# A change to a kernel

A Trainium2 kernel in raw Bass. Each change is traced through the code before it is run; then its result is given, and at the end why.

## The inputs

From the reference program:

~~~python
kernel_name = 'mk_conv_preact_d2_conv_nchw1024_r2_dc38d5'
_drawn_inputs = setup_inputs
def setup_inputs(seed: int=0):
    np.random.seed(seed)
    _w = jnp.asarray
    def _rec_inputs():
        import jax
        import jax.numpy as jnp
        _gk = jax.random.key(seed)
        x = -0.000125 + 0.9999 * jax.random.normal(jax.random.fold_in(_gk, 1), (8, 512, 32, 32), jnp.float32)
        return x
    x = _rec_inputs()
    def _L0_conv_setup():
        import jax, jax.numpy as jnp
        import numpy as np
        CS = 5
        PAD = CS // 2
        EPS = 1e-12
        key = jax.random.key(seed)
        k1, k2, k3 = jax.random.split(key, 3)
        B, C, H, W = (8, 512, 32, 32)
        OC, INC = (512, C + CS * CS)
        feature = jax.random.normal(k1, (B, C, H, W), dtype=jnp.float32)
        conv_w = jax.random.normal(k2, (OC, INC), dtype=jnp.float32) * 0.02
        conv_b = jax.random.normal(k3, (OC,), dtype=jnp.float32) * 0.02
        return {'feature': feature, 'conv_w': conv_w, 'conv_b': conv_b}
    _L0_conv_all = _L0_conv_setup()
    _L0_conv_in = {k: v for k, v in _L0_conv_all.items() if k in ('conv_w', 'conv_b')}
    del _L0_conv_all
    def _L1_conv_setup():
        import jax, jax.numpy as jnp
        import numpy as np
        K = 5
        PAD = K // 2
        EPS = 1e-12
        key = jax.random.key(seed)
        k1, k2, k3 = jax.random.split(key, 3)
        b, c, h, w = (8, 512, 32, 32)
        out_ch = 512
        feature = jax.random.normal(k1, (b, c, h, w), dtype=jnp.float32)
        conv_w = jax.random.normal(k2, (out_ch, c + K * K), dtype=jnp.float32) * 0.02
        conv_b = jax.random.normal(k3, (out_ch,), dtype=jnp.float32) * 0.02
        return {'feature': feature, 'conv_w': conv_w, 'conv_b': conv_b}
    _L1_conv_all = _L1_conv_setup()
    _L1_conv_in = {k: v for k, v in _L1_conv_all.items() if k in ('conv_w', 'conv_b')}
    del _L1_conv_all
    return {'x': x, 'L0_conv_conv_w': _L0_conv_in['conv_w'], 'L0_conv_conv_b': _L0_conv_in['conv_b'], 'L1_conv_conv_w': _L1_conv_in['conv_w'], 'L1_conv_conv_b': _L1_conv_in['conv_b']}
def setup_inputs(seed=0):
    import zlib
    import numpy as np
    out = dict(_drawn_inputs(seed))
    spreads = {}
    factors = {'L0_conv_conv_b': 4.569, 'L1_conv_conv_b': 4.788}
    for name, (base, spread) in spreads.items():
        noise = np.random.default_rng([zlib.crc32(name.encode()), seed]).standard_normal(out[name].shape)
        drawn = base * np.exp(spread * noise) if base else spread * noise
        out[name] = jnp.asarray(drawn.astype(out[name].dtype))
    for name, factor in factors.items():
        out[name] = (out[name] * factor).astype(out[name].dtype)
    return out
~~~

## The kernel

This version passes the check below.

~~~python
from contextlib import ExitStack
import concourse.bass as bass
from concourse import mybir
ALU = mybir.AluOpType
ACT = mybir.ActivationFunctionType
AX = mybir.AxisListType
F32 = mybir.dt.float32
F16 = mybir.dt.float16
I32 = mybir.dt.int32
P = 128
HALF = 512
BATCHES, LAYERS = 8, 2
UNITS = BATCHES * LAYERS
LEAD = 2
RING = 4
V_SCALE = 256.0
W_SCALE = 1024.0
def unit_layer(u):
    if u <= LEAD:
        return 0
    return 1 if u % 2 or u > UNITS - LEAD - 2 else 0
def unit_batch(u):
    if u <= LEAD:
        return u
    if unit_layer(u) == 0:
        return (u + LEAD) // 2
    return (u - LEAD - 1) // 2 if u < UNITS - LEAD else u - BATCHES
ORDER = [(unit_layer(u), unit_batch(u)) for u in range(UNITS)]
assert sorted(ORDER) == [(l, b) for l in range(LAYERS) for b in range(BATCHES)]
FIRST_LOOPED, PERIOD, TRIPS = 3, 4, 2
LAST_LOOPED = FIRST_LOOPED + PERIOD * TRIPS - 1
for _k in range(FIRST_LOOPED - 1, FIRST_LOOPED + PERIOD + 1):
    for _i in range(TRIPS):
        assert unit_layer(_k + PERIOD * _i) == unit_layer(_k)
        assert unit_batch(_k + PERIOD * _i) == unit_batch(_k) + _i * PERIOD // 2
def build(nc, x, w0, b0, w1, b1, out):
    B, C, HI, WI = x.shape
    PIX = HI * WI
    KT = C // P
    CI = w0.shape[1]
    S = 5
    R = S // 2
    NS = S * S
    GROUP = C // 32
    ROWS = P // WI
    BLOCKS = PIX // P
    BAND = (ROWS + 2 * R) * WI
    PAIRS = BLOCKS // 2
    REACH = 2 * R * WI + S
    CENTRE = R * WI + R
    SPAN = HALF // WI
    PW = WI + 2 * R
    PSZ = PW * (HI + 2 * R)
    BACK = 64
    NROWS = BACK + NS + 1
    MIR = (HI - 1) * PW + WI
    GPAD = 64
    GSZ = GPAD + BLOCKS * P * BAND + GPAD
    GROUPS = 2 * KT
    BN = 6
    assert (B, UNITS) == (BATCHES, B * LAYERS) and BAND * 2 == HALF
    weights = (w0, w1)
    biases = (b0, b1)
    x_v = x.rearrange("b (t p) h w -> b p t (h w)", p=P)
    out_v = out.rearrange("b (t p) h w -> b p t (h w)", p=P)
    ctx = ExitStack()
    with ctx:
        def sb(name, shape, dt):
            return ctx.enter_context(nc.sbuf_tensor(name, shape, dt))
        def ps(name, shape, dt):
            return ctx.enter_context(nc.psum_tensor(name, shape, dt))
        def sem(name):
            return ctx.enter_context(nc.semaphore(name))
        band_dram = nc.dram_tensor("band_dram", (2, GSZ), F32)
        rows_dram = nc.dram_tensor("rows_dram", (2, (NS + 1) * PSZ), F32)
        xs = sb("xs", [P, RING, KT, PIX], F32)
        opnd = sb("opnd", [P, RING, 2, KT, PIX], F16)
        wh = sb("wh", [P, LAYERS, KT, C], F16)
        whh = sb("whh", [P, LAYERS, KT, C], F16)
        wl = sb("wl", [P, LAYERS, KT, C], F16)
        wvol = sb("wvol", [P, LAYERS, C], F16)
        vol = sb("vol", [P, PIX], F16)
        v2 = sb("v2", [P, 2, PIX], F32)
        band = sb("band", [P, PAIRS, HALF], F32)
        skew = sb("skew", [P, BLOCKS, REACH], F32)
        nbr = sb("nbr", [P, BLOCKS, NROWS], F32)
        rows = sb("rows", [NROWS, PSZ], F32)
        mirror = sb("mirror", [NS, HI * PW], F32)
        rn_far = sb("rn_far", [NS, HI * PW], F32)
        rn_own = sb("rn_own", [NS, HI * PW], F32)
        corr = sb("corr", [NS, PIX], F32)
        act_out = sb("act_out", [P, 2, HALF], F32)
        ident = sb("ident", [P, P], F32)
        avg = sb("avg", [P, P], F32)
        stats = sb("stats", [P, KT, 2, BN], F32)
        mv = sb("mv", [P, KT, 2], F32)
        gmv = sb("gmv", [P, KT, 2], F32)
        gvar = sb("gvar", [P, KT], F32)
        gstd = sb("gstd", [P, KT], F32)
        grs = sb("grs", [P, KT], F32)
        gtmp = sb("gtmp", [P, KT], F32)
        affine = sb("affine", [P, 2, 2, KT], F32)
        nsq = sb("nsq", [P, BLOCKS], F32)
        nrm = sb("nrm", [P, BLOCKS], F32)
        rn0 = sb("rn0", [P, BLOCKS], F32)
        rtmp = sb("rtmp", [P, BLOCKS], F32)
        rn = sb("rn", [P, BLOCKS], F32)
        carrier = sb("carrier", [P, 16], F32)
        wmax = sb("wmax", [P, LAYERS, KT], F32)
        wup = sb("wup", [P, LAYERS, KT], F32)
        wdown = sb("wdown", [P, LAYERS, KT], F32)
        bias = sb("bias", [P, LAYERS, KT], F32)
        w_raw = [opnd[:, RING - LAYERS + l, :, :, :].rearrange("p a t n -> p (a t n)").bitcast(F32)
                 [:, 0:KT * CI].rearrange("p (t n) -> p t n", t=KT) for l in range(LAYERS)]
        conv_ps = ps("conv_ps", [P, 4, HALF], F32)
        gram_ps = ps("gram_ps", [P, 2, HALF], F32)
        turn_ps = ps("turn_ps", [P, 2, HALF], F32)
        const_step = sem("const_step")
        pads_out = sem("pads_out")
        w_in = [sem(f"w_in{l}") for l in range(LAYERS)]
        x_in = [[sem(f"x_in{q}_{t}") for t in range(KT)] for q in range(2)]
        x_out = [sem(f"x_out{t}") for t in range(KT)]
        w_step = sem("w_step")
        w_turned = sem("w_turned")
        w_high = sem("w_high")
        w_half = sem("w_half")
        w_low = sem("w_low")
        bn_step = sem("bn_step")
        group_avg = sem("group_avg")
        gn_step = sem("gn_step")
        gn_root = sem("gn_root")
        high = sem("high")
        twice = sem("twice")
        low = sem("low")
        gram = sem("gram")
        band_sb = sem("band_sb")
        band_out = sem("band_out")
        skew_in = sem("skew_in")
        rn_step = sem("rn_step")
        rn_root = sem("rn_root")
        turned = sem("turned")
        rows_v = sem("rows_v")
        rows_a = sem("rows_a")
        rows_out = sem("rows_out")
        mirror_in = sem("mirror_in")
        corr_step = sem("corr_step")
        vol_high = sem("vol_high")
        vol_low = sem("vol_low")
        conv = sem("conv")
        relu = sem("relu")
        x_sum = sem("x_sum")
        CONSTS = 11
        BN_STEPS = KT + KT + 2
        GN_STEPS = 11
        RN_STEPS = 8
        CORR_STEPS = 3
        W_STEPS = 6
        W_HIGHS = KT + 2
        W_LOWS = KT + 1
        def wait(eng, s, value):
            if not isinstance(value, int) or value > 0:
                eng.wait_ge(s, value)
        def ring_slot(b):
            return b % RING
        def slots(eng, step):
            for k in range(-1, FIRST_LOOPED):
                step(k, k, 0)
            with eng.Fori(0, TRIPS) as i:
                for k0 in range(FIRST_LOOPED, FIRST_LOOPED + PERIOD):
                    step(k0 + PERIOD * i, k0, i)
            for k in range(LAST_LOOPED + 1, UNITS + 1):
                step(k, k, 0)
        def valid(u):
            return 0 <= u < UNITS
        def w_turned_at(l, n):
            return conv_ps[:, n, :] if l == 0 and n < KT else gram_ps[:, n % 2, :]
        NORM_AT = lambda k0: 6 if k0 == 0 else 2
        TURN_AT = lambda k0: 6 if k0 == 0 else 4
        HOLD = 1
        W_AT = 3
        block = ctx.enter_context(nc.Block())
        @block.sync
        def _(sp):
            def load(b, slot, q):
                for t in range(KT):
                    sp.dma_start(xs[:, slot, t, :], x_v[b, :, t, :]).then_inc(x_in[q][t], 16)
            def load_weights(l):
                sp.dma_start(w_raw[l], weights[l].rearrange("(t p) c -> p t c", p=P)).then_inc(w_in[l], 16)
                with nc.allow_non_contiguous_dma(reason="512 bias values, once"):
                    sp.dma_start(bias[:, l, :], biases[l].rearrange("(t p) -> p t", p=P)).then_inc(w_in[l], 16)
            load(0, 0, 0)
            load(1, 1, 1)
            for l in range(LAYERS):
                load_weights(l)
            sp.wait_ge(const_step, CONSTS)
            for q in range(2):
                sp.dma_start(band_dram[q:q + 1, 0:GPAD], rows[0:1, 0:GPAD]).then_inc(pads_out, 16)
                sp.dma_start(band_dram[q:q + 1, GSZ - GPAD:GSZ], rows[0:1, 0:GPAD]).then_inc(pads_out, 16)
            sp.wait_ge(pads_out, 64)
            sp.wait_ge(bn_step, BN_STEPS)
            load(2, 2, 0)
            def tile_out(k, k0, i, t):
                b = unit_batch(k0 - 1) + 2 * i
                sp.wait_ge(x_sum, GROUPS * (k - 1) + 2 * t + 2)
                sp.dma_start(out_v[b, :, t, :], xs[:, ring_slot(b), t, :]).then_inc(x_out[t], 16)
            def tile_in(k, k0, i, t):
                b_0 = unit_batch(k0 - 1)
                b = b_0 + 2 * i
                if b_0 + RING < BATCHES:
                    sp.wait_ge(x_out[t], 16 * (b + 1))
                    sp.dma_start(xs[:, ring_slot(b), t, :], x_v[b + RING, :, t, :]).then_inc(x_in[b_0 % 2][t], 16)
            def band_through_dram(k, q):
                for p in range(PAIRS):
                    sp.wait_ge(band_sb, PAIRS * k + p + 1)
                    dst = bass.AP(band_dram, q * GSZ + GPAD + 2 * p * P * BAND,
                                  [[BAND, P], [P * BAND, 2], [1, BAND]])
                    sp.dma_start(dst, band[:, p, :].rearrange("p (a n) -> p a n", a=2)).then_inc(band_out, 16)
                sp.wait_ge(band_out, 16 * PAIRS * (k + 1))
                src = bass.AP(band_dram, q * GSZ + GPAD - R, [[BAND + 1, P], [P * BAND, BLOCKS], [1, REACH]])
                sp.dma_start(skew[:, :, :], src).then_inc(skew_in, 16)
            def rows_to_dram(k, q):
                sp.wait_ge(rows_v, k + 1)
                sp.wait_ge(rows_a, k + 1)
                sp.dma_start(rows_dram[q:q + 1, :].rearrange("a (s n) -> (a s) n", s=NS + 1),
                             rows[BACK:NROWS, :]).then_inc(rows_out, 16)
            def views_from_dram(k, q):
                sp.wait_ge(rows_out, 16 * (k + 1))
                base = q * (NS + 1) * PSZ
                sp.dma_start(mirror[:, 0:MIR],
                             bass.AP(rows_dram, base, [[S * PSZ + 1, S], [PSZ + PW, S], [1, MIR]])
                             ).then_inc(mirror_in, 16)
                sp.dma_start(rn_far[:, 0:MIR],
                             bass.AP(rows_dram, base + NS * PSZ, [[1, S], [PW, S], [1, MIR]])
                             ).then_inc(mirror_in, 16)
                sp.dma_start(rn_own[:, 0:MIR],
                             bass.AP(rows_dram, base + NS * PSZ + R * PW + R, [[0, NS], [1, MIR]])
                             ).then_inc(mirror_in, 16)
            def step(k, k0, i):
                finished = valid(k0 - 1) and unit_layer(k0 - 1) == 1
                if valid(k0):
                    band_through_dram(k, k0 % 2)
                if k0 == 0:
                    sp.wait_ge(bn_step, 2 * BN_STEPS)
                    load(3, 3, 1)
                if finished:
                    tile_out(k, k0, i, 0)
                    tile_in(k, k0, i, 0)
                    tile_out(k, k0, i, 1)
                if valid(k0):
                    rows_to_dram(k, k0 % 2)
                if finished:
                    tile_in(k, k0, i, 1)
                if valid(k0):
                    views_from_dram(k, k0 % 2)
                if finished:
                    for t in range(2, KT):
                        tile_out(k, k0, i, t)
                        tile_in(k, k0, i, t)
            slots(sp, step)
            for t in range(KT):
                sp.wait_ge(x_out[t], 16 * BATCHES)
        @block.gpsimd
        def _(pool):
            pool.memset(ident[:, :], 0.0).then_inc(const_step, 1)
            pool.memset(avg[:, :], 1.0 / GROUP).then_inc(const_step, 1)
            pool.wait_ge(const_step, 2)
            pool.affine_select(out=ident[:, :], in_=ident[:, :], compare_op=ALU.not_equal, fill=1.0, base=0,
                               pattern=[[-1, P]], channel_multiplier=1).then_inc(const_step, 1)
            avg_v = avg[:, :].rearrange("p (g c) -> p g c", c=GROUP)
            pool.affine_select(out=avg_v, in_=avg_v, compare_op=ALU.is_ge, fill=0.0, base=0,
                               pattern=[[-GROUP, P // GROUP], [0, GROUP]], channel_multiplier=1
                               ).then_inc(const_step, 1)
            pool.wait_ge(const_step, 4)
            pool.affine_select(out=avg_v, in_=avg_v, compare_op=ALU.is_ge, fill=0.0, base=GROUP - 1,
                               pattern=[[GROUP, P // GROUP], [0, GROUP]], channel_multiplier=-1
                               ).then_inc(const_step, 1)
            pool.memset(rows[:, :], 0.0).then_inc(const_step, 1)
            pool.memset(band[:, 0, 0:R * WI], 0.0).then_inc(const_step, 1)
            pool.memset(band[:, PAIRS - 1, HALF - R * WI:HALF], 0.0).then_inc(const_step, 1)
            pool.memset(vol[:, :], 0.0).then_inc(const_step, 1)
            pool.memset(wvol[:, :, :], 0.0).then_inc(const_step, 1)
            pool.memset(nbr[:, :, NS:BACK], 0.0).then_inc(const_step, 1)
            def half_weights(l):
                for t in range(KT):
                    pool.wait_ge(w_high, W_HIGHS * l + t + 1)
                    pool.tensor_scalar(whh[:, l, t, :], wh[:, l, t, :], 0.5, 1.0, ALU.mult, ALU.mult
                                       ).then_inc(w_half, 1)
            def correlation(k):
                own = rows[0:NS, :].rearrange("s (h w) -> s h w", w=PW)[:, R:R + HI, R:R + WI]
                mir, far, near = (a[:, :].rearrange("s (h w) -> s h w", w=PW)[:, :, 0:WI]
                                  for a in (mirror, rn_far, rn_own))
                dst = corr[:, :].rearrange("s (h w) -> s h w", w=WI)
                pool.wait_ge(mirror_in, 48 * (k + 1))
                pool.wait_ge(rows_v, k + 1)
                pool.wait_ge(rows_a, k + 1)
                pool.tensor_tensor(mir, mir, near, ALU.mult).then_inc(corr_step, 1)
                wait(pool, vol_low, k)
                wait(pool, vol_high, 2 * k)
                pool.tensor_tensor(dst, own, far, ALU.mult).then_inc(corr_step, 1)
                pool.wait_ge(corr_step, CORR_STEPS * k + 2)
                pool.tensor_tensor(dst, dst, mir, ALU.add).then_inc(corr_step, 1)
            def step(k, k0, i):
                if k0 < LAYERS and valid(k0):
                    half_weights(k0)
                if valid(k0):
                    correlation(k)
            slots(pool, step)
        @block.tensor
        def _(pe):
            pe.wait_ge(const_step, CONSTS)
            def average(u):
                pe.wait_ge(bn_step, BN_STEPS * (u + 1))
                wait(pe, rows_v, u - 1)
                pe.matmul(turn_ps[:, 0, 0:2 * KT], avg[:, :], mv[:, :, :].rearrange("p t s -> p (t s)"),
                          start=True, stop=True).then_inc(group_avg, 1)
            def turn_weights(l, n):
                pe.wait_ge(w_step, W_STEPS * (l + 1))
                bank = w_turned_at(l, n)
                if n == KT or n < 2:
                    pe.wait_ge(band_sb, PAIRS * (l + 1))
                if l == 1 and n >= 2:
                    pe.wait_ge(w_low, W_LOWS + n - 1)
                for m in range(KT):
                    cols = slice(n * P, (n + 1) * P) if n < KT else slice(C, CI)
                    last = pe.transpose(bank[0:cols.stop - cols.start, m * P:(m + 1) * P],
                                        w_raw[l][:, m, cols], ident[:, :])
                last.then_inc(w_turned, 1)
            def channels(u, slot, l, g):
                m, n = g // 2, g % 2
                wait(pe, relu, GROUPS * u + g - 3)
                for t in range(KT):
                    for w, part in ((wh, 0), (wl, 0), (whh, 1)):
                        pe.matmul(conv_ps[:, g % 4, :], w[:, l, t, m * P:(m + 1) * P],
                                  opnd[:, slot, part, t, n * HALF:(n + 1) * HALF],
                                  start=(t == 0 and w is wh), stop=False)
            def volume(l, g):
                m, n = g // 2, g % 2
                pe.matmul(conv_ps[:, g % 4, :], wvol[0:96, l, m * P:(m + 1) * P],
                          vol[0:96, n * HALF:(n + 1) * HALF], start=False, stop=True).then_inc(conv, 1)
            def step(k, k0, i):
                if valid(k0):
                    slot = k0 % RING
                    pe.wait_ge(high, KT * (k + 1))
                    pe.wait_ge(low, KT * (k + 1))
                    if k0 in (1, 2):
                        pe.wait_ge(w_low, W_LOWS * k0)
                    for p in range(PAIRS):
                        wait(pe, band_sb, PAIRS * k + p - 1)
                        for j in range(2 * p, 2 * p + 2):
                            r0 = max(ROWS * j - R, 0)
                            r1 = min(ROWS * (j + 1) + R, HI)
                            at = (j % 2) * BAND + (r0 - (ROWS * j - R)) * WI
                            for t in range(KT):
                                for part in range(2):
                                    last = pe.matmul(gram_ps[:, p % 2, at:at + (r1 - r0) * WI],
                                                     opnd[:, slot, 0, t, j * P:(j + 1) * P],
                                                     opnd[:, slot, part, t, r0 * WI:r1 * WI],
                                                     start=(t == 0 and part == 0),
                                                     stop=(t == KT - 1 and part == 1))
                        last.then_inc(gram, 1)
                u0 = k0 - 1
                if valid(u0):
                    u = k - 1
                    l = unit_layer(u0)
                    slot = u0 % RING
                for g in range(GROUPS):
                    if valid(k0 + 1) and g == 2:
                        average(k + 1)
                    if k0 == 0 and g == 3:
                        for n in range(KT + 1):
                            turn_weights(0, n)
                    if k0 == 1 and g >= W_AT:
                        turn_weights(1, g - W_AT)
                    if valid(k0) and g == TURN_AT(k0):
                        pe.wait_ge(rn_step, RN_STEPS * (k + 1))
                        if valid(k0 + 1):
                            pe.wait_ge(gn_step, GN_STEPS * (k + 1) + 1)
                        for j in range(BLOCKS):
                            last = pe.transpose(turn_ps[0:NROWS, j * P // HALF, j * P % HALF:j * P % HALF + P],
                                                nbr[:, j, :], ident[:, :])
                        last.then_inc(turned, 1)
                    if not valid(u0):
                        continue
                    if u0 in (0, LEAD + 1) and g == 0:
                        pe.wait_ge(w_half, KT * (l + 1))
                        pe.wait_ge(w_low, W_LOWS * (l + 1))
                    channels(u, slot, l, g)
                    hold = 3 if u0 in (0, UNITS - 1) else HOLD
                    if g == hold:
                        pe.wait_ge(vol_high, 2 * (u + 1))
                        pe.wait_ge(vol_low, u + 1)
                        for h in range(hold):
                            volume(l, h)
                    if g >= hold:
                        volume(l, g)
            slots(pe, step)
        @block.scalar
        def _(act):
            act.wait_ge(const_step, CONSTS)
            act.activation(carrier[:, 8:9], ident[:, 0:1], ACT.Sqrt)
            def high_weights(l, n):
                act.wait_ge(w_turned, (KT + 1) * l + n + 1)
                if n < KT:
                    act.activation(wh[:, l, n, :], w_turned_at(l, n), ACT.Copy).then_inc(w_high, 1)
                    return
                for at in (0, 32):
                    act.activation(wvol[at:at + NS, l, :], w_turned_at(l, n)[0:NS, :], ACT.Copy
                                   ).then_inc(w_high, 1)
            def norm_tile(u, u0, i, t):
                xt = xs[:, ring_slot(unit_batch(u0) + 2 * i), t, :]
                act.activation(opnd[:, u0 % RING, 0, t, :], xt, ACT.Identity, bias=affine[:, 0, 1, t:t + 1],
                               scale=affine[:, 0, 0, t:t + 1]).then_inc(high, 1)
            def volume_high(u):
                act.wait_ge(corr_step, CORR_STEPS * (u + 1))
                wait(act, conv, GROUPS * u)
                for at in (0, 64):
                    act.activation(vol[at:at + NS, :], corr[:, :], ACT.Copy, scale=V_SCALE / 2
                                   ).then_inc(vol_high, 1)
            def step(k, k0, i):
                u0, u = k0 - 1, k - 1
                for p in range(PAIRS):
                    if valid(k0):
                        act.wait_ge(gram, PAIRS * k + p + 1)
                        if p == 0:
                            wait(act, band_out, 16 * PAIRS * k)
                        a = R * WI if p == 0 else 0
                        z = HALF - (R * WI if p == PAIRS - 1 else 0)
                        act.activation(band[:, p, a:z], gram_ps[:, p % 2, a:z], ACT.Copy).then_inc(band_sb, 1)
                if valid(u0):
                    volume_high(u)
                for g in range(GROUPS):
                    if g == 2 and valid(k0 + 1):
                        act.wait_ge(gn_step, GN_STEPS * (k + 1) + 4)
                        act.activation(gstd[:, :], gvar[:, :], ACT.Sqrt).then_inc(gn_root, 1)
                    if g == NORM_AT(k0) and valid(k0):
                        act.wait_ge(rn_step, RN_STEPS * k + 1)
                        act.activation(nrm[:, :], nsq[:, :], ACT.Sqrt).then_inc(rn_root, 1)
                    if 2 <= g < 2 + KT and valid(k0 + 1):
                        if g == 2:
                            act.wait_ge(gn_step, GN_STEPS * (k + 2))
                        if k0 in (1, 2):
                            act.wait_ge(w_turned, (KT + 1) * k0)
                        norm_tile(k + 1, k0 + 1, i, g - 2)
                    if k0 == 0 and g == 7:
                        for n in range(KT + 1):
                            high_weights(0, n)
                    if k0 == 1 and g >= W_AT:
                        high_weights(1, g - W_AT)
                    if g == TURN_AT(k0) and valid(k0):
                        act.wait_ge(turned, k + 1)
                        wait(act, rows_out, 16 * k)
                        wait(act, corr_step, CORR_STEPS * k)
                        inner = rows[:, :].rearrange("s (h w) -> s h w", w=PW)[:, R + SPAN:R + 2 * SPAN, R:R + WI]
                        act.activation(inner, turn_ps[0:NROWS, 1, :].rearrange("s (h w) -> s h w", w=WI),
                                       ACT.Copy).then_inc(rows_a, 1)
                    if valid(u0):
                        l = unit_layer(u0)
                        m = g // 2
                        act.wait_ge(conv, GROUPS * u + g + 1)
                        wait(act, x_sum, GROUPS * u + g - 1)
                        act.activation(act_out[:, g % 2, :], conv_ps[:, g % 4, :], ACT.Relu,
                                       bias=bias[:, l, m:m + 1], scale=wdown[:, l, m:m + 1]).then_inc(relu, 1)
            slots(act, step)
        @block.vector
        def _(dve):
            dve.wait_ge(const_step, CONSTS)
            def carry_dve(at):
                dve.memset(carrier[:, at:at + 1], 0.0)
            def unit_stats(k, k0, i):
                u, u0 = k + 1, k0 + 1
                b_0 = unit_batch(u0)
                slot = ring_slot(b_0 + 2 * i)
                base = BN_STEPS * u
                if unit_layer(u0) == 1:
                    wait(dve, x_sum, GROUPS * (u - 2))
                    if not isinstance(u, int):
                        carry_dve(KT)
                for t in range(KT):
                    if unit_layer(u0) == 0:
                        dve.wait_ge(x_in[b_0 % 2][t], 16 * (b_0 // 2 + 1 + i))
                        if not isinstance(u, int):
                            carry_dve(t)
                    for h in range(2):
                        last = dve.bn_stats(stats[:, t, h, :], xs[:, slot, t, h * HALF:(h + 1) * HALF])
                    last.then_inc(bn_step, 1)
                if k0 >= 0:
                    dve.wait_ge(group_avg, u)
                wait(dve, bn_step, base + KT)
                if not isinstance(u, int):
                    carry_dve(KT + 1)
                for t in range(KT):
                    dve.bn_aggr(mv[:, t, :], stats[:, t, :, :].rearrange("p h s -> p (h s)")).then_inc(bn_step, 1)
                dve.wait_ge(bn_step, base + 2 * KT)
                dve.tensor_tensor(gtmp[:, :], mv[:, :, 0], mv[:, :, 0], ALU.mult).then_inc(bn_step, 1)
                dve.wait_ge(bn_step, base + 2 * KT + 1)
                dve.tensor_tensor(mv[:, :, 1], mv[:, :, 1], gtmp[:, :], ALU.add).then_inc(bn_step, 1)
                if valid(k0 - 1):
                    volume_low(k)
            def unit_affine(k, k0):
                u = k + 1
                base = GN_STEPS * u
                dve.wait_ge(group_avg, u + 1)
                dve.tensor_copy(gmv[:, :, :].rearrange("p t s -> p (t s)"), turn_ps[:, 0, 0:2 * KT]
                                ).then_inc(gn_step, 1)
                dve.wait_ge(gn_step, base + 1)
                dve.tensor_tensor(gtmp[:, :], gmv[:, :, 0], gmv[:, :, 0], ALU.mult).then_inc(gn_step, 1)
                dve.wait_ge(gn_step, base + 2)
                dve.tensor_tensor(gvar[:, :], gmv[:, :, 1], gtmp[:, :], ALU.subtract).then_inc(gn_step, 1)
                dve.wait_ge(gn_step, base + 3)
                dve.tensor_scalar(gvar[:, :], gvar[:, :], 0.0, 1e-5, ALU.max, ALU.add).then_inc(gn_step, 1)
                dve.wait_ge(gn_root, u + 1)
                dve.reciprocal(grs[:, :], gstd[:, :]).then_inc(gn_step, 1)
                dve.wait_ge(gn_step, base + 5)
                dve.tensor_tensor(gtmp[:, :], grs[:, :], grs[:, :], ALU.mult).then_inc(gn_step, 1)
                dve.wait_ge(gn_step, base + 6)
                dve.tensor_tensor(gtmp[:, :], gtmp[:, :], gvar[:, :], ALU.mult).then_inc(gn_step, 1)
                dve.wait_ge(gn_step, base + 7)
                dve.tensor_scalar(gtmp[:, :], gtmp[:, :], -0.5, 1.5, ALU.mult, ALU.add).then_inc(gn_step, 1)
                dve.wait_ge(gn_step, base + 8)
                wait(dve, high, KT * u)
                dve.scalar_tensor_tensor(out=affine[:, 0, 0, :], in0=grs[:, :], scalar=V_SCALE, in1=gtmp[:, :],
                                         op0=ALU.mult, op1=ALU.mult).then_inc(gn_step, 1)
                dve.wait_ge(gn_step, base + 9)
                dve.scalar_tensor_tensor(out=affine[:, 0, 1, :], in0=gmv[:, :, 0], scalar=-1.0,
                                         in1=affine[:, 0, 0, :], op0=ALU.mult, op1=ALU.mult).then_inc(gn_step, 1)
                dve.wait_ge(gn_step, base + 10)
                dve.tensor_scalar(affine[:, 1, :, :], affine[:, 0, :, :], 2.0, None, ALU.mult).then_inc(gn_step, 1)
            def low_tile(k, k0, i, t):
                u, slot = k + 1, (k0 + 1) % RING
                dve.wait_ge(gn_step, GN_STEPS * (k + 2))
                wait(dve, low, KT * u + t - 1)
                dve.tensor_scalar(v2[:, t % 2, :], xs[:, ring_slot(unit_batch(k0 + 1) + 2 * i), t, :],
                                  affine[:, 1, 0, t:t + 1], affine[:, 1, 1, t:t + 1], ALU.mult, ALU.add
                                  ).then_inc(twice, 1)
                dve.wait_ge(high, KT * u + t + 1)
                dve.wait_ge(twice, KT * u + t + 1)
                dve.scalar_tensor_tensor(out=opnd[:, slot, 1, t, :], in0=opnd[:, slot, 0, t, :], scalar=-2.0,
                                         in1=v2[:, t % 2, :], op0=ALU.mult, op1=ALU.add).then_inc(low, 1)
            def volume_low(k):
                u = k - 1
                dve.wait_ge(vol_high, 2 * u + 1)
                dve.scalar_tensor_tensor(out=vol[32:32 + NS, :], in0=corr[:, :], scalar=V_SCALE / 2,
                                         in1=vol[0:NS, :], op0=ALU.mult, op1=ALU.subtract).then_inc(vol_low, 1)
            def norms(k):
                base = RN_STEPS * k
                dve.wait_ge(skew_in, 16 * (k + 1))
                dve.tensor_scalar(nsq[:, :], skew[:, :, CENTRE], (V_SCALE * 1e-12) ** 2, None, ALU.max
                                  ).then_inc(rn_step, 1)
            def neighbours(k):
                base = RN_STEPS * k
                dve.wait_ge(rn_root, k + 1)
                dve.reciprocal(rn0[:, :], nrm[:, :]).then_inc(rn_step, 1)
                dve.wait_ge(rn_step, base + 2)
                dve.tensor_tensor(rtmp[:, :], rn0[:, :], rn0[:, :], ALU.mult).then_inc(rn_step, 1)
                dve.wait_ge(rn_step, base + 3)
                dve.tensor_tensor(rtmp[:, :], rtmp[:, :], nsq[:, :], ALU.mult).then_inc(rn_step, 1)
                dve.wait_ge(rn_step, base + 4)
                dve.tensor_scalar(rtmp[:, :], rtmp[:, :], -0.5, 1.5, ALU.mult, ALU.add).then_inc(rn_step, 1)
                dve.wait_ge(rn_step, base + 5)
                wait(dve, turned, k)
                dve.tensor_tensor(nbr[:, :, NROWS - 1], rn0[:, :], rtmp[:, :], ALU.mult).then_inc(rn_step, 1)
                dve.wait_ge(rn_step, base + 6)
                sk, n = skew[:, :, :], nbr[:, :, :]
                scale = bass.AP(n.tensor, n.offset + NROWS - 1, [list(n.ap[0]), [NROWS, BLOCKS], [0, S], [0, S]])
                for at, first, step_ in ((0, 0, 1), (BACK, REACH - 1, -1)):
                    src = bass.AP(sk.tensor, sk.offset + first,
                                  [list(sk.ap[0]), [REACH, BLOCKS], [step_, S], [step_ * WI, S]])
                    dst = bass.AP(n.tensor, n.offset + at, [list(n.ap[0]), [NROWS, BLOCKS], [S, S], [1, S]])
                    dve.tensor_tensor(dst, src, scale, ALU.mult).then_inc(rn_step, 1)
            def scale_weights(l):
                base = W_STEPS * l
                dve.wait_ge(w_in[l], 32)
                dve.tensor_reduce(wmax[:, l, :], w_raw[l], AX.X, ALU.max, apply_absolute_value=True
                                  ).then_inc(w_step, 1)
                dve.wait_ge(w_step, base + 1)
                dve.tensor_scalar(wmax[:, l, :], wmax[:, l, :], 2.0 ** -100, 2.0 ** 100, ALU.max, ALU.min
                                  ).then_inc(w_step, 1)
                dve.wait_ge(w_step, base + 2)
                bits = wmax[:, l, :].bitcast(I32)
                dve.tensor_scalar(bits, bits, 0x7F800000, None, ALU.bitwise_and).then_inc(w_step, 1)
                dve.wait_ge(w_step, base + 3)
                dve.reciprocal(wup[:, l, :], wmax[:, l, :]).then_inc(w_step, 1)
                dve.tensor_scalar(wdown[:, l, :], wmax[:, l, :], 1.0 / (W_SCALE * V_SCALE), None, ALU.mult
                                  ).then_inc(w_step, 1)
                dve.wait_ge(w_step, base + 4)
                for m in range(KT):
                    last = dve.tensor_scalar(w_raw[l][:, m, :], w_raw[l][:, m, :], wup[:, l, m:m + 1], W_SCALE,
                                             ALU.mult, ALU.mult)
                last.then_inc(w_step, 1)
            def low_weights(l, n):
                if n < KT:
                    dve.wait_ge(w_high, W_HIGHS * l + n + 1)
                    dve.tensor_tensor(wl[:, l, n, :], w_turned_at(l, n), wh[:, l, n, :], ALU.subtract
                                      ).then_inc(w_low, 1)
                    return
                dve.wait_ge(w_high, W_HIGHS * (l + 1))
                dve.tensor_tensor(wvol[64:64 + NS, l, :], w_turned_at(l, n)[0:NS, :], wvol[0:NS, l, :],
                                  ALU.subtract).then_inc(w_low, 1)
            def step(k, k0, i):
                u0, u = k0 - 1, k - 1
                if valid(k0 + 1):
                    unit_stats(k, k0, i)
                elif valid(u0):
                    volume_low(k)
                if k0 == 0:
                    scale_weights(0)
                for g in range(GROUPS):
                    if g == 2 and valid(k0 + 1):
                        unit_affine(k, k0)
                    if g == NORM_AT(k0) and valid(k0):
                        norms(k)
                        neighbours(k)
                    if 2 <= g < 2 + KT and valid(k0 + 1):
                        low_tile(k, k0, i, g - 2)
                    if k0 == 0 and g == 7:
                        for n in range(KT + 1):
                            low_weights(0, n)
                        scale_weights(1)
                    if k0 == 1 and g >= W_AT:
                        low_weights(1, g - W_AT)
                    if g == TURN_AT(k0) and valid(k0):
                        dve.wait_ge(turned, k + 1)
                        wait(dve, corr_step, CORR_STEPS * k)
                        wait(dve, rows_out, 16 * k)
                        inner = rows[:, :].rearrange("s (h w) -> s h w", w=PW)[:, R:R + SPAN, R:R + WI]
                        dve.tensor_copy(inner, turn_ps[0:NROWS, 0, :].rearrange("s (h w) -> s h w", w=WI)
                                        ).then_inc(rows_v, 1)
                    if valid(u0):
                        m, n = g // 2, g % 2
                        xt = xs[:, ring_slot(unit_batch(u0) + 2 * i), m, n * HALF:(n + 1) * HALF]
                        dve.wait_ge(relu, GROUPS * u + g + 1)
                        dve.tensor_tensor(xt, xt, act_out[:, g % 2, :], ALU.add).then_inc(x_sum, 1)
            slots(dve, step)
_INS = ['x', 'L0_conv_conv_w', 'L0_conv_conv_b', 'L1_conv_conv_w', 'L1_conv_conv_b']
def kernel(**inputs):
    import numpy as _np
    import concourse.bacc as _bacc
    from concourse import mybir as _mybir
    from concourse.bass_utils import run_bass_kernel_spmd as _run
    nc = _bacc.Bacc("TRN2", target_bir_lowering=False, num_devices=1)
    arrays, args = {}, []
    for name in _INS:
        a = _np.ascontiguousarray(inputs[name])
        arrays[f"in_{name}_dram"] = a
        args.append(nc.dram_tensor(f"in_{name}_dram", a.shape, _mybir.dt.from_np(a.dtype), kind="ExternalInput").ap())
    x = arrays["in_x_dram"]
    out = nc.dram_tensor("out_0_dram", x.shape, _mybir.dt.from_np(x.dtype), kind="ExternalOutput").ap()
    build(nc, *args, out)
    r = _run(nc, [arrays], core_ids=[0])
    return r.results[0]["out_0_dram"]
~~~

## The check

Each version is built for the chip and then run in the instruction-level simulator with its race detector on. The run must end, and the outputs must be finite and agree with the reference within bounds. A version can fail by a data race, a semaphore race, a deadlock, NaN or inf, wrong values, a read of memory that it has not written, or a refusal by the build. The simulator fills memory that was never written with NaN and refuses most reads of bytes that still belong to an earlier tile. The race detector takes semaphore waits and drains, with what follows from them, as order. Queue order serves between TensorE's matmuls and transposes, except in the row-tile case below; on another engine it does not order a compute instruction's write after an earlier compute instruction's read, whatever the distance. It also counts as data races, when nothing orders them, two engines on one PSUM bank and 32-partition quadrant, reads included; two matmuls from different row tiles of one tiling mode into one bank and quadrant; and two Pool instructions in which different Q7 cores both read or both write the same 16 partitions, the cores being counted from each operand's start partition. A wait on an engine's compute instruction covers its earlier compute instructions. Most reads of SBUF or PSUM bytes last written under another tensor's name are refused, padding included.

## Change 1, to the kernel above

~~~diff
--- before.py
+++ after.py
@@ -121,6 +121,7 @@
         x_in = [[sem(f"x_in{q}_{t}") for t in range(KT)] for q in range(2)]
         x_out = [sem(f"x_out{t}") for t in range(KT)]
         w_step = sem("w_step")
+        w_scaled = sem("w_scaled")
         w_turned = sem("w_turned")
         w_high = sem("w_high")
         w_half = sem("w_half")
@@ -154,7 +155,7 @@
         GN_STEPS = 11
         RN_STEPS = 8
         CORR_STEPS = 3
-        W_STEPS = 6
+        W_STEPS = 5
         W_HIGHS = KT + 2
         W_LOWS = KT + 1
         def wait(eng, s, value):
@@ -174,8 +175,9 @@
             return 0 <= u < UNITS
         def w_turned_at(l, n):
             return conv_ps[:, n, :] if l == 0 and n < KT else gram_ps[:, n % 2, :]
-        NORM_AT = lambda k0: 6 if k0 == 0 else 2
-        TURN_AT = lambda k0: 6 if k0 == 0 else 4
+        FIRST_AT = lambda k0: 0 if k0 == 1 else 2
+        NORM_AT = lambda k0: {0: 4, 1: 1}.get(k0, 2)
+        TURN_AT = lambda k0: 5 if k0 == 0 else 4
         HOLD = 1
         W_AT = 3
         block = ctx.enter_context(nc.Block())
@@ -255,6 +257,7 @@
                 if finished:
                     for t in range(2, KT):
                         tile_out(k, k0, i, t)
+                    for t in range(2, KT):
                         tile_in(k, k0, i, t)
             slots(sp, step)
             for t in range(KT):
@@ -280,6 +283,12 @@
             pool.memset(vol[:, :], 0.0).then_inc(const_step, 1)
             pool.memset(wvol[:, :, :], 0.0).then_inc(const_step, 1)
             pool.memset(nbr[:, :, NS:BACK], 0.0).then_inc(const_step, 1)
+            def scaled_weights(l):
+                pool.wait_ge(w_step, W_STEPS * (l + 1))
+                for m in range(KT):
+                    last = pool.tensor_scalar(w_raw[l][:, m, :], w_raw[l][:, m, :], wup[:, l, m:m + 1], W_SCALE,
+                                              ALU.mult, ALU.mult)
+                last.then_inc(w_scaled, 1)
             def half_weights(l):
                 for t in range(KT):
                     pool.wait_ge(w_high, W_HIGHS * l + t + 1)
@@ -300,10 +309,14 @@
                 pool.wait_ge(corr_step, CORR_STEPS * k + 2)
                 pool.tensor_tensor(dst, dst, mir, ALU.add).then_inc(corr_step, 1)
             def step(k, k0, i):
-                if k0 < LAYERS and valid(k0):
-                    half_weights(k0)
+                if k0 == 0:
+                    scaled_weights(0)
+                    half_weights(0)
                 if valid(k0):
                     correlation(k)
+                if k0 == 0:
+                    scaled_weights(1)
+                    half_weights(1)
             slots(pool, step)
         @block.tensor
         def _(pe):
@@ -314,7 +327,7 @@
                 pe.matmul(turn_ps[:, 0, 0:2 * KT], avg[:, :], mv[:, :, :].rearrange("p t s -> p (t s)"),
                           start=True, stop=True).then_inc(group_avg, 1)
             def turn_weights(l, n):
-                pe.wait_ge(w_step, W_STEPS * (l + 1))
+                pe.wait_ge(w_scaled, l + 1)
                 bank = w_turned_at(l, n)
                 if n == KT or n < 2:
                     pe.wait_ge(band_sb, PAIRS * (l + 1))
@@ -364,7 +377,7 @@
                     l = unit_layer(u0)
                     slot = u0 % RING
                 for g in range(GROUPS):
-                    if valid(k0 + 1) and g == 2:
+                    if valid(k0 + 1) and g == (1 if k0 == 1 else 2):
                         average(k + 1)
                     if k0 == 0 and g == 3:
                         for n in range(KT + 1):
@@ -429,18 +442,19 @@
                 if valid(u0):
                     volume_high(u)
                 for g in range(GROUPS):
-                    if g == 2 and valid(k0 + 1):
+                    if g == FIRST_AT(k0) and valid(k0 + 1):
                         act.wait_ge(gn_step, GN_STEPS * (k + 1) + 4)
                         act.activation(gstd[:, :], gvar[:, :], ACT.Sqrt).then_inc(gn_root, 1)
                     if g == NORM_AT(k0) and valid(k0):
                         act.wait_ge(rn_step, RN_STEPS * k + 1)
                         act.activation(nrm[:, :], nsq[:, :], ACT.Sqrt).then_inc(rn_root, 1)
-                    if 2 <= g < 2 + KT and valid(k0 + 1):
-                        if g == 2:
+                    t = g - FIRST_AT(k0)
+                    if 0 <= t < KT and valid(k0 + 1):
+                        if t == 0:
                             act.wait_ge(gn_step, GN_STEPS * (k + 2))
                         if k0 in (1, 2):
                             act.wait_ge(w_turned, (KT + 1) * k0)
-                        norm_tile(k + 1, k0 + 1, i, g - 2)
+                        norm_tile(k + 1, k0 + 1, i, t)
                     if k0 == 0 and g == 7:
                         for n in range(KT + 1):
                             high_weights(0, n)
@@ -567,6 +581,13 @@
                                   [list(sk.ap[0]), [REACH, BLOCKS], [step_, S], [step_ * WI, S]])
                     dst = bass.AP(n.tensor, n.offset + at, [list(n.ap[0]), [NROWS, BLOCKS], [S, S], [1, S]])
                     dve.tensor_tensor(dst, src, scale, ALU.mult).then_inc(rn_step, 1)
+            def first_rows(k):
+                dve.wait_ge(turned, k + 1)
+                wait(dve, corr_step, CORR_STEPS * k)
+                wait(dve, rows_out, 16 * k)
+                inner = rows[:, :].rearrange("s (h w) -> s h w", w=PW)[:, R:R + SPAN, R:R + WI]
+                dve.tensor_copy(inner, turn_ps[0:NROWS, 0, :].rearrange("s (h w) -> s h w", w=WI)
+                                ).then_inc(rows_v, 1)
             def scale_weights(l):
                 base = W_STEPS * l
                 dve.wait_ge(w_in[l], 32)
@@ -583,10 +604,6 @@
                 dve.tensor_scalar(wdown[:, l, :], wmax[:, l, :], 1.0 / (W_SCALE * V_SCALE), None, ALU.mult
                                   ).then_inc(w_step, 1)
                 dve.wait_ge(w_step, base + 4)
-                for m in range(KT):
-                    last = dve.tensor_scalar(w_raw[l][:, m, :], w_raw[l][:, m, :], wup[:, l, m:m + 1], W_SCALE,
-                                             ALU.mult, ALU.mult)
-                last.then_inc(w_step, 1)
             def low_weights(l, n):
                 if n < KT:
                     dve.wait_ge(w_high, W_HIGHS * l + n + 1)
@@ -605,26 +622,24 @@
                 if k0 == 0:
                     scale_weights(0)
                 for g in range(GROUPS):
-                    if g == 2 and valid(k0 + 1):
+                    if g == FIRST_AT(k0) and valid(k0 + 1):
                         unit_affine(k, k0)
                     if g == NORM_AT(k0) and valid(k0):
                         norms(k)
                         neighbours(k)
-                    if 2 <= g < 2 + KT and valid(k0 + 1):
-                        low_tile(k, k0, i, g - 2)
+                    if k0 == 0 and g == TURN_AT(k0):
+                        first_rows(k)
+                    t = g - FIRST_AT(k0)
+                    if 0 <= t < KT and valid(k0 + 1):
+                        low_tile(k, k0, i, t)
                     if k0 == 0 and g == 7:
                         for n in range(KT + 1):
                             low_weights(0, n)
                         scale_weights(1)
                     if k0 == 1 and g >= W_AT:
                         low_weights(1, g - W_AT)
-                    if g == TURN_AT(k0) and valid(k0):
-                        dve.wait_ge(turned, k + 1)
-                        wait(dve, corr_step, CORR_STEPS * k)
-                        wait(dve, rows_out, 16 * k)
-                        inner = rows[:, :].rearrange("s (h w) -> s h w", w=PW)[:, R:R + SPAN, R:R + WI]
-                        dve.tensor_copy(inner, turn_ps[0:NROWS, 0, :].rearrange("s (h w) -> s h w", w=WI)
-                                        ).then_inc(rows_v, 1)
+                    if k0 != 0 and g == TURN_AT(k0) and valid(k0):
+                        first_rows(k)
                     if valid(u0):
                         m, n = g // 2, g % 2
                         xt = xs[:, ring_slot(unit_batch(u0) + 2 * i), m, n * HALF:(n + 1) * HALF]
~~~

### Trace

1. Hunks in diff order.
 - New semaphore `w_scaled`; `W_STEPS` goes from 6 to 5.
 - `FIRST_AT` is new (0 at k0=1, else 2). `NORM_AT` becomes 4, 1, 2 for k0=0, 1, other. `TURN_AT(0)` becomes 5.
 - Sync: in the finished tail, both `tile_out` (t=2,3) precede both `tile_in`.
 - Pool: `scaled_weights(l)` writes `w_raw[l]` in place, and the step order around `correlation(0)` changes.
 - PE: `turn_weights` waits on `w_scaled`; at k0=1 `average` moves to g=1.
 - ACT and DVE: group-norm work and `norm_tile`/`low_tile` follow `FIRST_AT`. `first_rows` is factored out and comes before `low_tile` at k0=0.
 - DVE: the scaling loop leaves `scale_weights`.

2. Count of `w_step`. Remaining increments: reduce, clamp, bitwise_and, reciprocal, `wdown`, which is 5 per layer. For l=0 the inner waits are 1, 2, 3, 4; for l=1, base=5, they are 6, 7, 8, 9. Pool waits 5 and then 10, so reduce (a reader of `w_raw`) and the `wup` writer are both finished. Only DVE increments this semaphore, in order. The leftover `wait_ge(w_step, base + 4)` is met by the reciprocal and holds nothing further. `W_STEPS` has no use left other than these.

3. Is the Pool operation legal and its data written? It takes SBUF fp32 in and out, the pointer scalar `wup[:, l, m:m + 1]` and an immediate, with no PSUM operand. All operands start at partition 0, so each Q7 core stays on its own 16 partitions. The four instructions touch disjoint columns, and `last.then_inc(w_scaled, 1)` covers the earlier three. The DMA fill reaches Pool through DVE's `w_in[l]` wait and then `w_step`. `w_raw` is a bitcast view of `opnd`, so the tensor name does not change. The factors are powers of two, so the values are the same as before.

4. Later writers of `w_raw`. `w_raw[0]` is slot 2, written by `norm_tile` for unit 2 at k0=1, now from g=0. ACT waits `w_turned >= 5` there, which is after PE's five reads, which are after `w_scaled >= 1`. DVE's `low_tile` follows through `high`. Slot 3 is written at k0=2 after `w_turned >= 10`. Both Pool writes are therefore ordered before the overwrite.
 `wdown` for ACT: its Relu waits on `conv`; PE had waited `w_low`, a later DVE instruction than `wdown`. Covered.

5. Can Pool's order stall step 0? Pool waits w_step 5 (DVE before its g loop), scales, then `half_weights(0)` waits w_high 1..4. ACT gives these at g=7 after PE's `turn_weights(0)` at g=3, which needs `w_scaled` 1 and `band_sb` 4.
 - PE g=5 waits rn_step 8 and gn_step 12. DVE does `unit_affine(1)` at g=2, then `norms`/`neighbours` at g=4 with ACT's `nrm` also at g=4, ahead of `norm_tile` t=2 there.
 - DVE g=5: `first_rows(0)` waits `turned >= 1`, which PE gives without needing `low_tile` t=3. ACT does `norm_tile` t=3 and then its half of `rows`.
 - `correlation(0)` waits mirror_in 48, from Sync's step 0 after both halves of `rows`. Then `scaled_weights(1)` waits w_step 10, from DVE at g=7.
 No cycle appears.

6. Step k=1 is the tightest: DVE at g=0 now waits `group_avg >= 3`, while PE issues `average(2)` only at g=1. Before that PE has gram(1) (w_low 5) and `channels(0, ...)` at g=0, needing w_half 4 and w_low 5, with relu target -3. Then `average(2)` waits bn_step 30, met in DVE's `unit_stats`, and rows_v 1, from step 0. `unit_stats` ends with `volume_low(1)`, waiting vol_high 1; ACT's `volume_high(0)` needs corr_step 3, which comes before Pool's scaled(1). So `average(2)` runs.
 - ACT g=0: waits gn_step 26, root, waits 33, `norm_tile` t=0, then conv 1. DVE g=0: affine, `low_tile` t=0, then relu 1.
 - conv 1 comes from PE g=3 (hold=3). On the way PE does channels 1 and 2, then `turn_weights(1,0)`: w_scaled 2 and band_sb 8, neither depending on k=1's DVE loop. Then vol_high 2 and vol_low 1. conv reaches 4.
 - ACT g=0 finishes relu 1 and DVE x_sum 1. At g=1 DVE's `norms` gives rn_step 9, ACT gives rn_root 2, and `neighbours` brings rn_step to 16.
 - PE g=4 waits rn_step 16 and gn_step 23: both are reached with only conv 1 consumed. Its channels wait relu 1.
 - g=3: ACT's `high_weights(1,0)` waits w_turned 6, DVE subtracts, w_low 6; PE g=5 `turn_weights(1,2)` waits exactly 6. Then 7 at g=6 and 8 at g=7 follow.
 - Pool's `half_weights(1)` ends after ACT g=6; `correlation(1)` is first needed at step 2. No deadlock.

7. PSUM bank `turn_ps` 0. `average(2)` must follow DVE's copy in `first_rows(0)`: rows_v 1. It must also follow DVE's copy of unit 1's averages: bn_step 30 is later on DVE. Transposes at k=1 follow the copy of unit 2's averages by gn_step 23. Bank 1: ACT's read at k=0 gives rows_a 1, then corr_step 3, then vol_high 2, which PE waited at g=3, before g=4. Closed. For `gram_ps`, `turn_weights(1, 0)` and `(1, 1)` wait band_sb 8; later ones wait the DVE readers through `w_low`, themselves after ACT's `w_high`.

8. Shared scratch after the move to g=0.
 - `gtmp`: the mv addition reading it is bn_step 30, and DVE's wait on group_avg 3 follows PE's wait on that value.
 - `affine`: `wait(dve, high, KT * u)` is 8; DVE's own earlier reads were covered by `twice`.
 - `v2[0]`: low 7 covers t=2 of unit 1.
 - `nsq`: DVE rewrites it at k=1 g=1 after rn_root 1 and its own rn_step waits. ACT rewrites `nrm` after rn_step 9, past the reciprocal.
 - `nbr`: waits `turned >= 1`.
 - `skew`: its k=1 DMA follows band_sb of k=1, from gram(1), issued after PE waited rn_step 8. For k=2, PE's rn_step 16 wait at g=4 does the same.
 - `rows`: `first_rows(1)` keeps corr_step 3 and rows_out 16.

9. Sync tail. At k=4 (unit 3, b=0), `tile_out` t=2 waits x_sum 30 and t=3 waits 32; then the loads wait x_out[2], x_out[3] at 16. x_sum 32 comes from DVE's g=7 of step 4, whose inputs were loaded earlier. In the loop the same form holds with b+2i; at the end `b_0 + RING < BATCHES` is false for the final units and no load is issued. Each `x_in[q][t]` still gets its DMAs in the former order. The views were already queued before this tail.

10. Other trips: for k0=-1 and k0≥2, `FIRST_AT` is 2, `NORM_AT` 2 and `TURN_AT` 4, the old values. DVE order at g=4 is also unchanged: `low_tile`, then `first_rows`. `t` in both steps is a Python integer.

11. Weighing. No fault was met. The riskiest new access is Pool's in-place write of `w_raw`, against PE's reads and ACT's reuse of the slot; `pe.wait_ge(w_scaled, l + 1)` with `act.wait_ge(w_turned, (KT + 1) * k0)` closes it. The g=0/g=1 offset at k0=1 also closes, since `average(2)` needs nothing from DVE's g=0. The forecast is a pass.

Verdict before the run: it passes the check (chance of passing: 90 in 100).

### Result

The version passed the check.

## Why change 1 passed

A near version deadlocked:

~~~text
DeadlockException: Deadlock detected!
simulate(): machine quiescent with 20 timeline(s) still parked — deadlock:
  core 0 I-1005: parked on SemWait { wait: SyncWait { sync_type: semaphore, id: 133, ant_name: Some("rn_step"), wait_mode: sem_ge_imm, wait_value: Some(16), wait_reg: None }, receive_overhead_ns: 12 }
  core 0 I-108: parked on SemWait { wait: SyncWait { sync_type: semaphore, id: 136, ant_name: Some("rows_v"), wait_mode: sem_ge_imm, wait_value: Some(2), wait_reg: None }, receive_overhead_ns: 0 }
[cut]
~~~

From that version to this one:

~~~diff
--- before.py
+++ after.py
@@ -178,5 +178,5 @@
         FIRST_AT = lambda k0: 0 if k0 == 1 else 2
         NORM_AT = lambda k0: {0: 4, 1: 1}.get(k0, 2)
-        TURN_AT = lambda k0: {0: 5, 1: 3}.get(k0, 4)
+        TURN_AT = lambda k0: 5 if k0 == 0 else 4
         HOLD = 1
         W_AT = 3
~~~

The tightest place is step k=1, where PE's transposes wait on DVE's `neighbours` while DVE waits on PE's convolution.

For unit 0 `hold` is 3, so PE's first `conv` increments come at g=3, after that trip's turn check. DVE at g=0 ends with `dve.wait_ge(relu, GROUPS * u + g + 1)`, which is relu 1. ACT gives relu 1 only after conv 1. DVE runs `norms` and `neighbours` at g=1, past that wait.

`TURN_AT = lambda k0: 5 if k0 == 0 else 4` puts PE's wait for rn_step 16 at g=4. By then g=3 has issued conv 1 to 4, so relu 1 comes, DVE passes g=0 and rn_step reaches 16.

The near version has `{0: 5, 1: 3}`. PE waits for rn_step 16 at g=3, ahead of the first `volume`. No conv, no relu 1, no `neighbours`: a cycle. Its message shows a wait for rn_step 16, which is `RN_STEPS * (k + 1)` at k=1, and one for rows_v 2, a wait downstream of those transposes. The message does not name I-1005's engine, but in the code only PE's turn wait asks for rn_step 16: ACT's waits ask for `RN_STEPS * k + 1`, and DVE's at k=1 for 10 to 14.

The deciding rule, that an engine issues nothing past its own unmet wait, comes from the code's loop order and the message.

On a chip. No chip run of this version is shown, and a pass in the simulator leaves that open.

The trace in hindsight. Step 6 decided it: it takes conv to 4 at g=3 and finds rn_step 16 and gn_step 23 "reached with only conv 1 consumed" at g=4. Recounted, those values hold, as do bn_step 30, gn_step 26 and 33, and the w_low targets 6, 7 and 8. Step 11 ranks Pool's in-place write of `w_raw` as riskiest, whereas the near version broke at the turn point that step 6 had closed. The pass settles for the checker that Pool's new order in step 0 and the scratch reuse at k0=1 raise no fault.

To carry over. When a wait is moved to an earlier trip of an unrolled multi-engine loop, check that the waiting engine has already issued, ahead of that wait, everything the producer needs from it to reach that value, above all where a held first unit delays its first increment.
